# A change to a kernel

A Trainium2 kernel in raw Bass. Each change is traced through the code before it is run; then its result is given, and at the end why.

## The inputs

From the reference program:

~~~python
kernel_name = 'mk_hybrid_d1_jaxref_r4_c8ff23'
~~~

The reference program's inputs, by name, type and shape:

~~~text
L0_attn_a_x: float32 [2, 2048, 512]
L0_attn_a_conv_w: float32 [3, 512, 384]
L0_attn_a_conv_b: float32 [384]
L0_attn_a_wq: float32 [128, 8, 64]
L0_attn_a_bq: float32 [8, 64]
L0_attn_a_wk: float32 [128, 8, 64]
L0_attn_a_bk: float32 [8, 64]
L0_attn_a_wv: float32 [128, 8, 64]
L0_attn_a_bv: float32 [8, 64]
L0_attn_a_wo: float32 [8, 64, 128]
L0_attn_a_bo: float32 [128]
L0_attn_a_proj_w: float32 [128, 512]
L0_attn_a_proj_b: float32 [512]
L0_attn_b_Wq: float32 [512, 512]
L0_attn_b_Wk: float32 [512, 512]
L0_attn_b_Wv: float32 [512, 512]
L0_attn_b_Wo: float32 [512, 512]
L0_ffn_A: float32 [8, 64, 512]
L0_ffn_B: float32 [8, 512, 64]
L0_ffn_Wr: float32 [8, 512]
L0_ffn_br: float32 [8]
~~~

## The kernel

This version passes the check below. Parts that the changes do not touch are left out, as marked.

~~~python
import concourse.bass as bass
from concourse import mybir
from contextlib import ExitStack
fp32 = mybir.dt.float32
f32r = mybir.dt.float32r
ALU = mybir.AluOpType
ACT = mybir.ActivationFunctionType
AX = mybir.AxisListType
P = 128
D = 512
KT = D // P
TOKENS = 4096
BATCH = 2
T = TOKENS // BATCH
CHUNK = 512
TT = CHUNK // P
# ... lines 17 to 22 left out
A_SCALE = A_DIM ** -0.5
EXPERTS, RANK = 8, 64
B_HEADS, B_DIM = 16, 32
TQ = T // P
B_SCALE = T ** -0.5
# ... lines 28 to 33 left out
def product(pe, out, stationary, moving, at, mv, first, last):
    pe.matmul(out, stationary.high[at], moving.high[mv], start=first, stop=False)
    pe.matmul(out, stationary.low[at], moving.high[mv], start=False, stop=False)
    return pe.matmul(out, stationary.high[at], moving.low[mv], start=False, stop=last)
def load_weights(nc, weights, others=()):
    with ExitStack() as ctx:
        raw = [ctx.enter_context(nc.sbuf_tensor(f"{n}_raw", list(s.high.shape), fp32)) for n, _, s in weights]
        arrived = [ctx.enter_context(nc.semaphore(f"{n}_arrived")) for n, _, _ in weights]
        others_in = ctx.enter_context(nc.semaphore("others_in"))
        weight_high = ctx.enter_context(nc.semaphore("weight_high"))
        block = ctx.enter_context(nc.Block())
        @block.sync
        def _(sp):
            for (_, view, _), tile, sem in zip(weights, raw, arrived):
                sp.dma_start(tile[:], view).then_inc(sem, 16)
            for tile, view in others:
                sp.dma_start(tile, view).then_inc(others_in, 16)
            if others:
                sp.wait_ge(others_in, 16 * len(others))
        @block.scalar
        def _(act):
            for (_, _, split), tile, sem in zip(weights, raw, arrived):
                act.wait_ge(sem, 16)
                act.activation(split.high[:], tile[:], ACT.Copy).then_inc(weight_high, 1)
        @block.vector
        def _(dve):
# ... lines 60 to 65 stand in the diff
            return ctx.enter_context(nc.sbuf_tensor(f"{name}_{tag}", shape, fp32))
        def sem(name):
            return ctx.enter_context(nc.semaphore(f"{name}_{tag}"))
        self.x = sbuf("x", [P, TT, D])
        self.xn = sbuf("xn", [P, TT, D])
        self.stats = sbuf("stats", [P, TT, 6])
        self.moments = sbuf("moments", [P, TT, 2])
        self.var_eps = sbuf("var_eps", [P, TT])
        self.rstd = sbuf("rstd", [P, TT])
        self.eps = sbuf("eps", [P, TT])
# ... lines 76 to 79 left out
        self.norm_steps = sem("norm_steps")
        self.xn_ready = sem("xn_ready")
        self.constants_set = sem("constants_set")
    def load(self, sp, view, i):
        sp.wait_ge(self.xn_ready, i)
        sp.dma_start(self.x[:], view[bass.ds(i * CHUNK, CHUNK), :].rearrange("(t p) d -> p t d", p=P)).then_inc(
            self.x_loaded, 16
        )
    def take_moments(self, dve, i):
# ... lines 89 to 93 left out
        dve.wait_ge(self.constants_set, 2)
# ... lines 95 to 98 left out
    def set_constants(self, pool):
        pool.memset(self.minus_half[:], -0.5).then_inc(self.constants_set, 1)
        pool.memset(self.eps[:], EPS).then_inc(self.constants_set, 1)
        pool.wait_ge(self.constants_set, 2)
    def apply(self, pool, i):
        pool.wait_ge(self.moments_ready, i + 1)
        pool.tensor_tensor(self.var_eps[:], self.moments[:, :, 1], self.eps[:], ALU.add).then_inc(self.norm_steps, 1)
        pool.tensor_tensor(
            self.xn[:], self.x[:], self.moments[:, :, 0:1].broadcast_to([P, TT, D]), ALU.subtract
        ).then_inc(self.norm_steps, 1)
        pool.wait_ge(self.norm_steps, 3 * i + 1)
        pool.tensor_tensor(self.rstd[:], self.var_eps[:], self.minus_half[:], ALU.pow).then_inc(self.norm_steps, 1)
        pool.wait_ge(self.norm_steps, 3 * i + 3)
        pool.tensor_tensor(
            self.xn[:], self.xn[:], self.rstd[:].rearrange("p (t a) -> p t a", a=1).broadcast_to([P, TT, D]), ALU.mult
        ).then_inc(self.xn_ready, 1)
def all_but_last(engine, body):
    with engine.Fori(0, CHUNKS - 1) as i:
        body(i, False)
    body(CHUNKS - 1, True)
def turn(pe, bank, source, columns, identity):
    for t in range(TT):
        last = pe.transpose(bank[:, t * P : (t + 1) * P], source[:, t, columns], identity[:])
    return last
def tile(n):
    return slice(n * P, (n + 1) * P)
def conv_attention(nc, x_in, x_out, w):
    with ExitStack() as ctx:
        def sbuf(name, shape, dt=fp32):
            return ctx.enter_context(nc.sbuf_tensor(f"{name}_a", shape, dt))
        def sem(name):
            return ctx.enter_context(nc.semaphore(f"{name}_a"))
# ... lines 131 to 134 left out
        identity = sbuf("identity", [P, P])
# ... lines 136 to 167 left out
        banks = ctx.enter_context(nc.psum_tensor("banks_a", [P, BANKS, CHUNK], fp32))
# ... lines 169 to 171 left out
        exp_done, sums_inverted, probs_ready = sem("exp_done"), sem("sums_inverted"), sem("probs_ready")
        residual_loaded, residual_ready, stored = sem("residual_loaded"), sem("residual_ready"), sem("stored")
# ... lines 174 to 190 left out
        def _(sp):
            def chunk(i, last):
                sp.wait_ge(stored, 16 * i)
# ... lines 194 to 201 left out
                ).then_inc(stored, 16)
            norm.load(sp, x_in, 0)
            all_but_last(sp, chunk)
            sp.wait_ge(stored, 16 * CHUNKS)
# ... lines 206 to 230 left out
        def _(pe):
            with pe.Fori(0, CHUNKS) as i:
# ... lines 233 to 241 left out
                for k in range(KT):
                    turn(pe, fill(X0 + k), norm.xn, tile(k), identity).then_inc(bank_filled, 1)
# ... lines 244 to 253 left out
                for what, j in order:
                    e = j % 2
                    if what == "q":
                        out = fill(Q[j], CONV0)
                        product(pe, out, wq, qkv[0], (slice(None), tile(j)), slice(None), True, True).then_inc(bank_filled, 1)
                    elif what == "k":
                        out = fill(K[j], CONV0 + 1)
                        product(pe, out, wk, qkv[1], (slice(None), tile(j)), slice(None), True, True).then_inc(bank_filled, 1)
                    elif what == "v":
                        for t in range(TT):
                            out = fill(V0 + t, CONV0 + 2)
                            product(pe, out, qkv[2], wv, (slice(None), tile(t)), slice(None), True, True).then_inc(bank_filled, 1)
                    elif what == "s":
                        for h in range(2):
                            out = fill(S[j] + h, K[j])
                            rows = slice(64 * h, 64 * h + 64)
# ... lines 270 to 272 left out
                    elif what == "t":
                        for h in range(2):
                            out = fill(PT[j] + h)
                            pe.wait_ge(probs_ready, 2 * PAIRS * i + 2 * j + h + 1)
                            turn(pe, out, probs[e][h], slice(0, P), identity).then_inc(bank_filled, 1)
# ... lines 278 to 290 left out
                for t in range(TT):
                    out = fill(OUT0 + t, MIX)
                    product(pe, out, mixT, proj, (slice(None), tile(t)), slice(None), True, True).then_inc(bank_filled, 1)
        @block.scalar
        def _(act):
            act.wait_ge(halo_cleared, 2)
            with act.Fori(0, CHUNKS) as i:
# ... lines 298 to 313 left out
                for what, j in order:
# ... lines 315 to 322 left out
                    elif what == "s":
                        for h in range(2):
                            act.wait_ge(peak_ready, 2 * PAIRS * i + 2 * j + h + 1)
                            for t in range(TT):
                                last = act.activation(
                                    probs[e][h][:, t, :], masked[h][:, t, :], ACT.Exp, bias=minus_peak[e][h][:, t : t + 1],
                                    scale=A_SCALE, accum_out=sums[e][h][:, t : t + 1],
# ... lines 330 to 334 left out
                    else:
                        for h in range(2):
                            rows = slice(64 * h, 64 * h + 64)
# ... lines 338 to 340 left out
        def _(dve):
            dve.wait_ge(halo_cleared, 2)
            norm.take_moments(dve, 0)
            def chunk(i, last_chunk):
# ... lines 345 to 368 left out
                for what, j in order:
# ... lines 370 to 396 left out
                    else:
                        for h in range(2):
                            rows = slice(64 * h, 64 * h + 64)
# ... lines 400 to 408 left out
def routed_experts(nc, x_in, x_out, w, tag):
    with ExitStack() as ctx:
        def sbuf(name, shape, dt=fp32):
            return ctx.enter_context(nc.sbuf_tensor(f"{name}_{tag}", shape, dt))
        def sem(name):
            return ctx.enter_context(nc.semaphore(f"{name}_{tag}"))
# ... lines 415 to 417 left out
        identity = sbuf("identity", [P, P])
# ... lines 419 to 433 left out
        exps = sbuf("exps", [P, TT, EXPERTS])
# ... lines 435 to 437 left out
        first = sbuf("first", [P, TT])
# ... lines 439 to 443 left out
        banks = ctx.enter_context(nc.psum_tensor(f"banks_{tag}", [P, BANKS, CHUNK], fp32))
        bank_filled, high_ready, bank_drained = sem("bank_filled"), sem("high_ready"), sem("bank_drained")
        router_filled, gate_steps, exp_done = sem("router_filled"), sem("gate_steps"), sem("exp_done")
        residual_loaded, stored = sem("residual_loaded"), sem("stored")
        RING, X0, H0, HT0, OUT0, TILES = 4, 0, 4, 8, 12, 16
        LOGITS = RING
        GATE_STEPS = 9
# ... lines 451 to 520 left out
        def _(dve):
            norm.take_moments(dve, 0)
            def chunk(i, last_chunk):
# ... lines 524 to 530 left out
                at = GATE_STEPS * i
# ... lines 532 to 536 left out
                dve.wait_ge(gate_steps, at + 1)
                dve.tensor_reduce(peak[:], logits[:], AX.X, ALU.max).then_inc(gate_steps, 1)
                dve.wait_ge(gate_steps, at + 2)
                dve.tensor_tensor(shifted[:], logits[:], over_experts(peak[:]), ALU.subtract).then_inc(gate_steps, 1)
                dve.wait_ge(gate_steps, at + 3)
# ... lines 542 to 544 left out
                dve.wait_ge(gate_steps, at + 4)
                dve.tensor_reduce(first[:], ranked[:], AX.X, ALU.max).then_inc(gate_steps, 1)
                dve.wait_ge(gate_steps, at + 5)
                dve.tensor_tensor(chosen[:], ranked[:], over_experts(first[:]), ALU.is_equal).then_inc(gate_steps, 1)
                dve.wait_ge(exp_done, i + 1)
                dve.tensor_reduce(total[:], exps[:], AX.X, ALU.add).then_inc(gate_steps, 1)
                dve.wait_ge(gate_steps, at + 7)
                dve.reciprocal(weight[:], total[:]).then_inc(gate_steps, 1)
                dve.wait_ge(gate_steps, at + 8)
# ... lines 554 to 556 left out
                dve.wait_ge(gate_steps, at + 9)
# ... lines 558 to 575 left out
def project_qkv(nc, x_in, qT, kT, v, w):
    with ExitStack() as ctx:
        def sbuf(name, shape, dt=fp32):
            return ctx.enter_context(nc.sbuf_tensor(f"{name}_p", shape, dt))
        def sem(name):
            return ctx.enter_context(nc.semaphore(f"{name}_p"))
        weights = [Split(sbuf, n, [P, KT, D]) for n in ("Wq", "Wk", "Wv")]
        identity = sbuf("identity", [P, P])
# ... lines 584 to 589 left out
        values = sbuf("values", [P, TT, D])
        banks = ctx.enter_context(nc.psum_tensor("banks_p", [P, BANKS, CHUNK], fp32))
# ... lines 592 to 595 left out
        HEAD_PAIRS = B_HEADS // 2
# ... lines 597 to 599 left out
        def _(sp):
            with sp.Fori(0, BATCH) as b:
                with sp.Fori(0, CHUNKS_PER_SEQUENCE) as c:
                    i = b * CHUNKS_PER_SEQUENCE + c
                    for at, dst, src, done in ((Q0, qT, outT[0], queries_stored), (K0, kT, outT[1], keys_stored)):
                        sp.wait_ge(bank_drained, TILES * i + at + KT)
                        for half, part in ((0, src.high), (1, src.low)):
                            for k in range(KT):
# ... lines 608 to 610 left out
                                ).then_inc(done, 16)
# ... lines 612 to 633 left out
        def _(pe):
            with pe.Fori(0, CHUNKS) as i:
# ... lines 636 to 640 left out
                for k in range(KT):
                    turn(pe, fill(X0 + k), norm.xn, tile(k), identity).then_inc(bank_filled, 1)
# ... lines 643 to 654 left out
        def _(act):
            with act.Fori(0, CHUNKS) as i:
                for at, split, done in ((X0, xT, None), (Q0, outT[0], queries_stored), (K0, outT[1], keys_stored)):
                    if done is not None:
                        act.wait_ge(done, 2 * KT * 16 * i)
                    for k in range(KT):
                        act.wait_ge(bank_filled, TILES * i + at + k + 1)
                        act.activation(split.high[:, k, :], banks[:, (at + k) % BANKS, :], ACT.Copy).then_inc(high_ready, 1)
        @block.vector
        def _(dve):
            norm.take_moments(dve, 0)
            def chunk(i, last_chunk):
                for at, split, done in ((X0, xT, None), (Q0, outT[0], queries_stored), (K0, outT[1], keys_stored)):
                    if done is not None:
                        dve.wait_ge(done, 2 * KT * 16 * i)
                    for k in range(KT):
                        dve.wait_ge(high_ready, SPLITS * i + at + k + 1)
# ... lines 672 to 677 left out
                for t in range(TT):
                    dve.wait_ge(bank_filled, TILES * i + V0 + t + 1)
                    dve.tensor_copy(values[:, t, :], banks[:, (V0 + t) % BANKS, :]).then_inc(bank_drained, 1)
            all_but_last(dve, chunk)
HEAD_PAIRS = B_HEADS // 2
PAIR_DIM = 2 * B_DIM
WITH_SUM = B_DIM + 1
def sum_later_values(nc, v, later, w):
    with ExitStack() as ctx:
        def sbuf(name, shape, dt=fp32):
            return ctx.enter_context(nc.sbuf_tensor(f"{name}_s", shape, dt))
        def sem(name):
            return ctx.enter_context(nc.semaphore(f"{name}_s"))
        values = sbuf("values", [P, TQ, D])
        rest = sbuf("rest", [P, TQ, D])
        sums = sbuf("sums", [P, TQ, D])
        after = sbuf("after", [P, P])
        ones = sbuf("ones", [P, P])
        banks = ctx.enter_context(nc.psum_tensor("banks_s", [P, BANKS, D], fp32))
        values_loaded, constants_loaded, ones_set = sem("values_loaded"), sem("constants_loaded"), sem("ones_set")
        rest_ready, bank_filled, bank_drained, stored = sem("rest_ready"), sem("bank_filled"), sem("bank_drained"), sem("stored")
        block = ctx.enter_context(nc.Block())
        def by_pair(a, b, t):
            return a[bass.ds(b * HEAD_PAIRS, HEAD_PAIRS), tile(t), :].rearrange("g p c -> p g c")
        @block.sync
        def _(sp):
            sp.dma_start(after[:], w["after"]).then_inc(constants_loaded, 16)
            with sp.Fori(0, BATCH) as b:
                sp.wait_ge(bank_filled, TQ * b)
                for t in reversed(range(TQ)):
                    sp.dma_start(
                        values[:, t, :].rearrange("p (g c) -> p g c", c=PAIR_DIM), by_pair(v, b, t)
                    ).then_inc(values_loaded, 16)
                sp.wait_ge(bank_drained, TQ * (b + 1))
                for t in range(TQ):
                    sp.dma_start(
                        by_pair(later, b, t), sums[:, t, :].rearrange("p (g c) -> p g c", c=PAIR_DIM)
                    ).then_inc(stored, 16)
            sp.wait_ge(stored, 16 * TQ * BATCH)
        @block.gpsimd
        def _(pool):
# ... lines 719 to 721 left out
            with pool.Fori(0, BATCH) as b:
                pool.wait_ge(bank_filled, TQ * b)
                pool.wait_ge(values_loaded, 16 * TQ * (b + 1))
                for t in reversed(range(TQ - 1)):
                    pool.wait_ge(rest_ready, (TQ - 1) * b + TQ - 2 - t)
                    pool.tensor_tensor(rest[:, t, :], rest[:, t + 1, :], values[:, t + 1, :], ALU.add).then_inc(rest_ready, 1)
        @block.tensor
        def _(pe):
            pe.wait_ge(constants_loaded, 16)
            pe.wait_ge(ones_set, 2)
            with pe.Fori(0, BATCH) as b:
                pe.wait_ge(values_loaded, 16 * TQ * (b + 1))
                for n, t in enumerate(reversed(range(TQ))):
# ... lines 735 to 737 left out
                    pe.matmul(banks[:, n % BANKS, :], after[:], values[:, t, :], start=True, stop=False)
                    pe.matmul(banks[:, n % BANKS, :], ones[:], rest[:, t, :], start=False, stop=True).then_inc(bank_filled, 1)
        @block.scalar
        def _(act):
            with act.Fori(0, BATCH) as b:
                act.wait_ge(stored, 16 * TQ * b)
                for n, t in enumerate(reversed(range(TQ))):
                    act.wait_ge(bank_filled, TQ * b + n + 1)
                    act.activation(sums[:, t, :], banks[:, n % BANKS, :], ACT.Copy).then_inc(bank_drained, 1)
def causal_product_attention(nc, qT, kT, v, later, context, w):
    with ExitStack() as ctx:
        def sbuf(name, shape, dt=fp32):
            return ctx.enter_context(nc.sbuf_tensor(f"{name}_b", shape, dt))
        def sem(name):
            return ctx.enter_context(nc.semaphore(f"{name}_b"))
        ROWS = 3 * B_DIM
        PEAK_ROW = ROWS
        QC = T // CHUNK
        GPAIRS = BATCH * HEAD_PAIRS
        units = [(c, j) for c in range(QC) for j in range(TT * c + TT)]
        UNITS = len(units)
# ... lines 759 to 777 stand in the diff
        later_part = [sbuf(f"later_part{e}", [P, TQ, 2, WITH_SUM]) for e in range(2)]
        exps = [sbuf(f"exps{n}", [P, 2, CHUNK]) for n in range(KEPT)]
        identity = sbuf("identity", [P, P])
        upto = sbuf("upto", [P, P])
        since = sbuf("since", [P, P])
        scratch = [sbuf(f"scratch{n}", [P, P]) for n in range(2)]
        piece_peaks = sbuf("piece_peaks", [P, 2, TQ, 6])
        peaks = sbuf("peaks", [P, 2, TQ])
        minus_peaks = sbuf("minus_peaks", [P, 2 * TQ], f32r)
        minus_peaks_T = sbuf("minus_peaks_T", [2 * TQ, P], f32r)
        later_weight = sbuf("later_weight", [P, 2, TQ])
        sumsT = sbuf("sumsT", [P, CHUNK])
        numerator = sbuf("numerator", [P, TT, 2, WITH_SUM])
# ... lines 791 to 800 stand in the diff
        later_weight_ready, later_part_ready = sem("later_weight_ready"), sem("later_part_ready")
        scores_filled, exp_done, diagonal_masked = sem("scores_filled"), sem("exp_done"), sem("diagonal_masked")
        products_done, sums_copied, chunk_turned, norm_steps, chunk_out = (
# ... lines 804 to 830 stand in the diff
                        sp.dma_start(
                            dst[:, :, h, 0:B_DIM],
                            src[g, :, h * B_DIM : (h + 1) * B_DIM].rearrange("(t p) c -> p t c", p=P),
                        ).then_inc(done, 16)
            def load_peak_rows(e, g):
# ... lines 836 to 860 stand in the diff
            for e in range(2):
# ... lines 862 to 871 stand in the diff
            for h in range(2):
                pool.tensor_copy(later_values[:, :, h, B_DIM], counts[:]).then_inc(counts_set, 1)
            pool.wait_ge(counts_set, 2)
            def weigh_later(e, g):
                pool.wait_ge(later_loaded, 16 * VALUE_LOADS * (g + 1))
                pool.wait_ge(later_weight_ready, g + 1)
                pool.tensor_tensor(
                    later_part[e][:], later_values[:],
# ... lines 880 to 914 stand in the diff
                pe.transpose(banks[0 : 2 * TQ, 0, 0:P], minus_peaks[:].bitcast(fp32), identity[:]).then_inc(peaks_turned, 1)
# ... lines 916 to 994 stand in the diff
                before = min(CHUNK, P * i - CHUNK * k)
                dve.wait_ge(piece_filled, PIECES * g + n + 1)
                if before:
                    last = dve.tensor_reduce(piece_peaks[:, h, i, k : k + 1], banks[:, n % 2, 0:before], AX.X, ALU.max)
                if k == i // TT and before:
                    last = dve.tensor_tensor_reduce(
                        scratch[n % 2][:], banks[:, n % 2, before : before + P], upto[:], 1.0, -BIG, ALU.mult, ALU.max,
                        piece_peaks[:, h, i, 4:5],
                    )
                elif k == i // TT:
                    dve.tensor_tensor(scratch[n % 2][:], banks[:, n % 2, 0:P], upto[:], ALU.mult).then_inc(blocks_masked, 1)
                    dve.wait_ge(blocks_masked, 2 * QC * g + h * QC + k + 1)
                    last = dve.tensor_reduce(piece_peaks[:, h, i, 4:5], scratch[n % 2][:], AX.X, ALU.max)
                last.then_inc(piece_taken, 1)
            def finish_peaks(g):
# ... lines 1010 to 1056 stand in the diff
            return ctx.enter_context(nc.sbuf_tensor(f"{name}_o", shape, dt))
        def sem(name):
            return ctx.enter_context(nc.semaphore(f"{name}_o"))
        wo = Split(sbuf, "Wo", [P, KT, D])
        identity = sbuf("identity", [P, P])
        load_weights(nc, [("Wo", w["Wo"].rearrange("(k p) n -> p k n", p=P), wo)], [(identity[:], w["identity"])])
        mixed = [sbuf(f"mixed{e}", [P, TT, D]) for e in range(2)]
        result = [sbuf(f"result{e}", [P, TT, D]) for e in range(2)]
        mixedT = Split(sbuf, "mixedT", [P, KT, CHUNK])
        banks = ctx.enter_context(nc.psum_tensor("banks_o", [P, BANKS, CHUNK], fp32))
        bank_filled, high_ready, bank_drained = sem("bank_filled"), sem("high_ready"), sem("bank_drained")
        context_loaded = [sem(f"context_loaded{e}") for e in range(2)]
        residual_loaded = [sem(f"residual_loaded{e}") for e in range(2)]
        stored = [sem(f"stored{e}") for e in range(2)]
# ... lines 1071 to 1075 left out
        def _(sp):
            with sp.Fori(0, BATCH) as b:
                with sp.Fori(0, ROUNDS_PER_SEQUENCE) as c:
                    r = b * ROUNDS_PER_SEQUENCE + c
                    for e in range(2):
                        sp.wait_ge(bank_filled, TILES * 2 * r)
                        for t in range(TT):
                            sp.dma_start(
                                mixed[e][:, t, :].rearrange("p (g c) -> p g c", c=PAIR_DIM),
                                context[
                                    bass.ds(b * HEAD_PAIRS, HEAD_PAIRS), bass.ds(c * 2 * CHUNK + e * CHUNK + t * P, P), :
                                ].rearrange("g p c -> p g c"),
                            ).then_inc(context_loaded[e], 16)
                        sp.wait_ge(stored[e], 16 * r)
                        sp.dma_start(
                            result[e][:], x_in[bass.ds(r * 2 * CHUNK + e * CHUNK, CHUNK), :].rearrange("(t p) d -> p t d", p=P)
                        ).then_inc(residual_loaded[e], 16)
        @block.gpsimd
        def _(pool):
            with pool.Fori(0, ROUNDS) as r:
                for e in range(2):
                    pool.wait_ge(bank_drained, TILES * 2 * r + TILES * (e + 1))
                    pool.dma_start(
                        x_out[bass.ds(r * 2 * CHUNK + e * CHUNK, CHUNK), :].rearrange("(t p) d -> p t d", p=P), result[e][:]
                    ).then_inc(stored[e], 16)
            for e in range(2):
                pool.wait_ge(stored[e], 16 * ROUNDS)
        @block.tensor
        def _(pe):
            with pe.Fori(0, ROUNDS) as r:
                for e in range(2):
                    at = r * (2 * TILES) + e * TILES
                    pe.wait_ge(context_loaded[e], 16 * TT * (r + 1))
                    for k in range(KT):
                        pe.wait_ge(bank_drained, at)
                        turn(pe, banks[:, X0 + k, :], mixed[e], tile(k), identity).then_inc(bank_filled, 1)
                    for t in range(TT):
                        pe.wait_ge(bank_drained, at + KT)
                        for k in range(KT):
                            last = product(
                                pe, banks[:, OUT0 + t, :], mixedT, wo, (slice(None), k, tile(t)), (slice(None), k),
# ... lines 1117 to 1141 left out
def hybrid_block(nc, w, x, out):
# ... lines 1143 to 1145 left out
    qT, kT = (scratch(n, [2, BATCH * D, T]) for n in ("qT", "kT"))
    v, later, context = (scratch(n, [BATCH * HEAD_PAIRS, T, PAIR_DIM]) for n in ("v", "later", "context"))
# ... lines 1148 to 1195 left out
~~~

## The check

Each version is built for the chip and then run in the instruction-level simulator with its race detector on. The run must end, and the outputs must be finite and agree with the reference within bounds. A version can fail by a data race, a semaphore race, a deadlock, NaN or inf, wrong values, a read of memory that it has not written, or a refusal by the build. The simulator fills memory that was never written with NaN and refuses most reads of bytes that still belong to an earlier tile.

## Change 1, to the kernel above

~~~diff
--- before.py
+++ after.py
@@ -60,6 +60,9 @@
             for n, ((_, _, split), tile) in enumerate(zip(weights, raw)):
                 dve.wait_ge(weight_high, n + 1)
                 dve.tensor_tensor(split.low[:], tile[:], split.high[:].bitcast(fp32), ALU.subtract)
+def wait_for(engine, semaphore, value):
+    if not isinstance(value, int) or value > 0:
+        engine.wait_ge(semaphore, value)
 class Norm:
     def __init__(self, nc, ctx, tag):
         def sbuf(name, shape):
@@ -759,19 +762,19 @@
         pieces = [(h, i, k) for h in range(2) for i in range(TQ) for k in range(i // TT + 1)]
         PIECES = len(pieces)
         LAG = 2
-        PIECE_FROM, PIECE_TO = 6, 36
+        PIECE_TO = 36
         PEAKS_AT = PIECE_TO + 1
-        TURN_LAG = 2
+        TURN_LAG = 3
         KEPT = 4
         DIAGONALS = TQ
         ends = [sum(TT * d + TT for d in range(c + 1)) - 1 for c in range(QC)]
         NORM_STEPS = 2
         def pieces_at(u):
             def before(u):
-                return PIECES * min(max(u - PIECE_FROM, 0), PIECE_TO - PIECE_FROM) // (PIECE_TO - PIECE_FROM)
+                return PIECES * min(u, PIECE_TO) // PIECE_TO
             return range(before(u), before(u + 1))
-        queries = [[sbuf(f"queries{e}{h}", [P, T], f32r) for h in range(2)] for e in range(2)]
-        keys = [[sbuf(f"keys{e}{h}", [P, T], f32r) for h in range(2)] for e in range(2)]
+        queries = [sbuf(f"queries{e}", [P, 2, T], f32r) for e in range(2)]
+        keys = [sbuf(f"keys{e}", [P, 2, T], f32r) for e in range(2)]
         values = [sbuf(f"values{e}", [P, TQ, 2, WITH_SUM]) for e in range(2)]
         later_values = sbuf("later_values", [P, TQ, 2, WITH_SUM])
         counts = sbuf("counts", [P, TQ])
@@ -791,10 +794,11 @@
         over_sum = sbuf("over_sum", [P, TT, 2])
         out = sbuf("out", [P, TQ, 2, B_DIM])
         banks = ctx.enter_context(nc.psum_tensor("banks_b", [P, BANKS, CHUNK], fp32))
-        SCORES, PRODUCTS, TURNED = 2, 6, 7
+        SCORES, PRODUCTS = 2, 6
         constants_loaded, constants_set, counts_loaded = sem("constants_loaded"), sem("constants_set"), sem("counts_loaded")
         counts_set = sem("counts_set")
-        heads_loaded = [sem(f"heads_loaded{h}") for h in range(2)]
+        queries_loaded = [sem(f"queries_loaded{c}") for c in range(QC)]
+        keys_loaded = [sem(f"keys_loaded{c}") for c in range(QC)]
         values_loaded, later_loaded = sem("values_loaded"), sem("later_loaded")
         piece_filled, piece_taken, peaks_taken, peaks_negated = sem("piece_filled"), sem("piece_taken"), sem("peaks_taken"), sem("peaks_negated")
         peaks_turned, peaks_copied, peak_rows_loaded = sem("peaks_turned"), sem("peaks_copied"), sem("peak_rows_loaded")
@@ -804,27 +808,49 @@
             sem("products_done"), sem("sums_copied"), sem("chunk_turned"), sem("norm_steps"), sem("chunk_out"))
         stored, blocks_masked = sem("stored"), sem("blocks_masked")
         block = ctx.enter_context(nc.Block())
-        HEAD_LOADS, VALUE_LOADS = 6, 2
-        def for_pairs(engine, step):
-            with engine.Fori(0, GPAIRS // 2 - 1) as r:
-                step(0, r * 2, True)
-                step(1, r * 2 + 1, True)
-            step(0, GPAIRS - 2, True)
-            step(1, GPAIRS - 1, False)
+        PARTS = 3
+        VALUE_LOADS = 2
+        TAIL = LAG + TURN_LAG + 1
+        def for_pairs(engine, at, rounds=(GPAIRS - 2) // 2):
+            def step(e, g, first=False):
+                for u in range(UNITS):
+                    if u < TAIL and not first:
+                        at(1 - e, g - 1, UNITS + u)
+                    at(e, g, u)
+            step(0, 0, first=True)
+            with engine.Fori(0, rounds) as r:
+                step(1, r * 2 + 1)
+                step(0, r * 2 + 2)
+            for g in range(2 * rounds + 1, GPAIRS):
+                step(g % 2, g)
+            for u in range(TAIL):
+                at(1, GPAIRS - 1, UNITS + u)
+        def is_last(g):
+            return isinstance(g, int) and g == GPAIRS - 1
         def query_start(c, j):
             return max(CHUNK * c, P * j)
+        def is_diagonal(u):
+            c, j = units[u]
+            return j >= TT * c
+        def diagonals(u):
+            return sum(is_diagonal(n) for n in range(u + 1))
         @block.sync
         def _(sp):
             for dst, name in ((identity, "identity"), (upto, "upto"), (since, "since")):
                 sp.dma_start(dst[:], w[name]).then_inc(constants_loaded, 16)
             sp.dma_start(counts[:], w["later_counts"]).then_inc(counts_loaded, 16)
-            def load_heads(e, g):
-                for h in range(2):
-                    rows = bass.ds(g * PAIR_DIM + h * B_DIM, B_DIM)
-                    for n, (qpart, kpart) in enumerate(((0, 0), (1, 0), (0, 1))):
-                        at = slice(n * B_DIM, (n + 1) * B_DIM)
-                        sp.dma_start(queries[e][h][at, :].bitcast(fp32), qT[qpart, rows, :]).then_inc(heads_loaded[h], 16)
-                        sp.dma_start(keys[e][h][at, :].bitcast(fp32), kT[kpart, rows, :]).then_inc(heads_loaded[h], 16)
+            def load_chunk(e, g, c, tiles, view, done, halves):
+                for n, half in enumerate(halves):
+                    sp.dma_start(
+                        tiles[e][n * B_DIM : (n + 1) * B_DIM, :, c * CHUNK : (c + 1) * CHUNK].bitcast(fp32),
+                        view[half, bass.ds(g * PAIR_DIM, PAIR_DIM), c * CHUNK : (c + 1) * CHUNK].rearrange(
+                            "(h r) t -> r h t", h=2
+                        ),
+                    ).then_inc(done[c], 16)
+            def load_queries(e, g, c):
+                load_chunk(e, g, c, queries, qT, queries_loaded, (0, 1, 0))
+            def load_keys(e, g, c):
+                load_chunk(e, g, c, keys, kT, keys_loaded, (0, 0, 1))
             def load_values(e, g):
                 for dst, src, done in ((values[e], v, values_loaded), (later_values, later, later_loaded)):
                     for h in range(2):
@@ -836,25 +862,37 @@
                 sp.wait_ge(peaks_copied, g + 1)
                 for h in range(2):
                     sp.dma_start(
-                        queries[e][h][PEAK_ROW : PEAK_ROW + 1, :].bitcast(fp32).rearrange("a (t p) -> a t p", p=P),
+                        queries[e][PEAK_ROW : PEAK_ROW + 1, h, :].bitcast(fp32).rearrange("a (t p) -> a t p", p=P),
                         minus_peaks_T[h * TQ : (h + 1) * TQ, :].bitcast(fp32),
                     ).then_inc(peak_rows_loaded, 16)
-            load_heads(0, 0)
-            load_values(0, 0)
+            for e in range(2):
+                for c in range(QC):
+                    load_queries(e, e, c)
+                    load_keys(e, e, c)
+                if e == 0:
+                    load_values(0, 0)
             load_peak_rows(0, 0)
-            def step(e, g, has_next):
-                if has_next:
-                    sp.wait_ge(scores_filled, UNITS * g)
-                    load_heads(1 - e, g + 1)
-                    sp.wait_ge(products_done, UNITS * g)
+            def at(e, g, u):
+                if u == LAG and not is_last(g):
+                    wait_for(sp, products_done, UNITS * g)
                     sp.wait_ge(later_part_ready, g + 1)
                     load_values(1 - e, g + 1)
+                if u == PEAKS_AT and not is_last(g):
                     load_peak_rows(1 - e, g + 1)
-                sp.wait_ge(chunk_out, QC * (g + 1))
-                sp.dma_start(
-                    context[g, :, :].rearrange("(t p) c -> p t c", p=P), out[:].rearrange("p t h c -> p t (h c)")
-                ).then_inc(stored, 16)
-            for_pairs(sp, step)
+                if not isinstance(g, int) or g < GPAIRS - 2:
+                    for c in range(QC):
+                        if u == ends[c] + 1:
+                            sp.wait_ge(scores_filled, UNITS * g + ends[c] + 1)
+                            load_queries(e, g + 2, c)
+                        if u == ends[QC - 2] + 1 + TT * (c + 1):
+                            sp.wait_ge(scores_filled, UNITS * g + ends[QC - 2] + 1 + TT * (c + 1))
+                            load_keys(e, g + 2, c)
+                if u == UNITS + LAG + TURN_LAG:
+                    sp.wait_ge(chunk_out, QC * (g + 1))
+                    sp.dma_start(
+                        context[g, :, :].rearrange("(t p) c -> p t c", p=P), out[:].rearrange("p t h c -> p t (h c)")
+                    ).then_inc(stored, 16)
+            for_pairs(sp, at, (GPAIRS - 2) // 2 - 1)
             sp.wait_ge(stored, 16 * GPAIRS)
         @block.gpsimd
         def _(pool):
@@ -862,10 +900,10 @@
                 pool.memset(values[e][:, :, :, B_DIM:], 1.0).then_inc(constants_set, 1)
             pool.memset(sumsT[:], 0.0).then_inc(constants_set, 1)
             pool.memset(piece_peaks[:], 0.0).then_inc(constants_set, 1)
-            for n, (e, h) in enumerate(((0, 0), (0, 1), (1, 0), (1, 1))):
-                pool.wait_ge(constants_set, 4 + n)
-                pool.memset(keys[e][h][PEAK_ROW : PEAK_ROW + 1, :].bitcast(fp32), 1.0).then_inc(constants_set, 1)
-            pool.wait_ge(constants_set, 8)
+            for e in range(2):
+                pool.wait_ge(constants_set, 4 + e)
+                pool.memset(keys[e][PEAK_ROW : PEAK_ROW + 1, :, :].bitcast(fp32), 1.0).then_inc(constants_set, 1)
+            pool.wait_ge(constants_set, 6)
             pool.memset(piece_peaks[:, :, TQ - 1, 5:6], -BIG).then_inc(constants_set, 1)
             pool.wait_ge(constants_loaded, 16 * 3)
             pool.wait_ge(counts_loaded, 16)
@@ -880,35 +918,33 @@
                     later_weight[:].rearrange("p h (t a) -> p t h a", a=1).broadcast_to([P, TQ, 2, WITH_SUM]), ALU.mult,
                 ).then_inc(later_part_ready, 1)
             weigh_later(0, 0)
-            def step(e, g, has_next):
-                diagonal = 0
-                for u, (c, j) in enumerate(units):
-                    if j >= TT * c:
-                        pool.wait_ge(exp_done, UNITS * g + u + 1)
-                        block_ = exps[u % KEPT][:, :, 0:P]
-                        pool.tensor_tensor(
-                            block_, block_, since[:].rearrange("p (a q) -> p a q", a=1).broadcast_to([P, 2, P]), ALU.mult
-                        ).then_inc(diagonal_masked, 1)
-                        diagonal += 1
-                    if u == PEAKS_AT and has_next:
-                        weigh_later(1 - e, g + 1)
-            for_pairs(pool, step)
+            def at(e, g, u):
+                if u < UNITS and is_diagonal(u):
+                    pool.wait_ge(exp_done, UNITS * g + u + 1)
+                    corner = exps[u % KEPT][:, :, 0:P]
+                    pool.tensor_tensor(
+                        corner, corner, since[:].rearrange("p (a q) -> p a q", a=1).broadcast_to([P, 2, P]), ALU.mult
+                    ).then_inc(diagonal_masked, 1)
+                if u == PEAKS_AT and not is_last(g):
+                    wait_for(pool, chunk_out, QC * g)
+                    weigh_later(1 - e, g + 1)
+            for_pairs(pool, at)
         @block.tensor
         def _(pe):
             pe.wait_ge(constants_loaded, 16 * 3)
-            pe.wait_ge(constants_set, 9)
+            pe.wait_ge(constants_set, 7)
             def piece(e, g, n):
                 h, i, k = pieces[n]
-                if (i, k) == (0, 0):
-                    pe.wait_ge(heads_loaded[h], 16 * HEAD_LOADS * (g + 1))
+                if h == 0 and i % TT == 0 and k == 0:
+                    pe.wait_ge(queries_loaded[i // TT], 16 * PARTS * (g + 1))
+                    pe.wait_ge(keys_loaded[i // TT], 16 * PARTS * (g + 1))
                 if n == 0:
-                    pe.wait_ge(peaks_copied, g)
-                if n >= 2:
-                    pe.wait_ge(piece_taken, PIECES * g + n - 1)
+                    wait_for(pe, peaks_copied, g)
+                wait_for(pe, piece_taken, PIECES * g + n - 1)
                 width = min(CHUNK, P * (i + 1) - CHUNK * k)
                 pe.matmul(
-                    banks[:, n % 2, 0:width], queries[e][h][0:ROWS, tile(i)],
-                    keys[e][h][0:ROWS, CHUNK * k : CHUNK * k + width], start=True, stop=True,
+                    banks[:, n % 2, 0:width], queries[e][0:ROWS, h, tile(i)],
+                    keys[e][0:ROWS, h, CHUNK * k : CHUNK * k + width], start=True, stop=True,
                 ).then_inc(piece_filled, 1)
             def turn_peaks(g):
                 pe.wait_ge(peaks_negated, g + 1)
@@ -916,79 +952,86 @@
             for n in range(PIECES):
                 piece(0, 0, n)
             turn_peaks(0)
-            def step(e, g, has_next):
-                diagonal = 0
-                for u in range(UNITS + LAG + TURN_LAG + 1):
-                    for c, end in enumerate(ends):
-                        if u == end + LAG + TURN_LAG:
-                            pe.wait_ge(sums_copied, QC * g + c + 1)
-                            pe.wait_ge(chunk_out, QC * g + c)
-                            for t in range(TT):
-                                last = pe.transpose(banks[:, TURNED, tile(t)], sumsT[:, tile(t)], identity[:])
-                            last.then_inc(chunk_turned, 1)
-                    if u < UNITS:
-                        c, j = units[u]
-                        if has_next:
-                            for n in pieces_at(u):
-                                piece(1 - e, g + 1, n)
-                            if u == PEAKS_AT:
-                                turn_peaks(g + 1)
-                        if u == 0:
-                            pe.wait_ge(peak_rows_loaded, 32 * (g + 1))
-                        pe.wait_ge(exp_done, UNITS * g + max(u - 1, 0))
-                        q0 = query_start(c, j)
-                        width = CHUNK * (c + 1) - q0
-                        for h in range(2):
-                            last = pe.matmul(
-                                banks[:, SCORES + 2 * (u % 2) + h, 0:width], keys[e][h][0 : ROWS + 1, tile(j)],
-                                queries[e][h][0 : ROWS + 1, q0 : q0 + width], start=True, stop=True,
-                            )
-                        last.then_inc(scores_filled, 1)
-                    if LAG <= u < UNITS + LAG:
-                        n = u - LAG
-                        c, j = units[n]
-                        pe.wait_ge(exp_done, UNITS * g + n + 1)
-                        if n == 0:
-                            pe.wait_ge(values_loaded, 16 * VALUE_LOADS * (g + 1))
-                        if j >= TT * c:
-                            diagonal += 1
-                            pe.wait_ge(diagonal_masked, DIAGONALS * g + diagonal)
-                        if j == 0:
-                            pe.wait_ge(sums_copied, QC * g + c)
-                        width = CHUNK * (c + 1) - query_start(c, j)
-                        for h in range(2):
-                            last = pe.matmul(
-                                banks[64 * h : 64 * h + WITH_SUM, PRODUCTS, CHUNK - width :], values[e][:, j, h, :],
-                                exps[n % KEPT][:, h, 0:width], start=j == 0, stop=j == TT * c + TT - 1,
-                            )
-                        last.then_inc(products_done, 1)
-            for_pairs(pe, step)
+            def turn_sums(g, c):
+                pe.wait_ge(sums_copied, QC * g + c + 1)
+                for t in range(TT):
+                    last = pe.transpose(banks[:, PRODUCTS + c % 2, tile(t)], sumsT[:, tile(t)], identity[:])
+                last.then_inc(chunk_turned, 1)
+            def scores(e, g, u):
+                c, j = units[u]
+                if u == 0:
+                    pe.wait_ge(peak_rows_loaded, 32 * (g + 1))
+                wait_for(pe, exp_done, UNITS * g + u - 1)
+                q0 = query_start(c, j)
+                width = CHUNK * (c + 1) - q0
+                for h in range(2):
+                    last = pe.matmul(
+                        banks[:, SCORES + 2 * (u % 2) + h, 0:width], keys[e][0 : ROWS + 1, h, tile(j)],
+                        queries[e][0 : ROWS + 1, h, q0 : q0 + width], start=True, stop=True,
+                    )
+                last.then_inc(scores_filled, 1)
+            def products(e, g, u):
+                c, j = units[u]
+                pe.wait_ge(exp_done, UNITS * g + u + 1)
+                if u == 0:
+                    pe.wait_ge(values_loaded, 16 * VALUE_LOADS * (g + 1))
+                if is_diagonal(u):
+                    pe.wait_ge(diagonal_masked, DIAGONALS * g + diagonals(u))
+                if j == 0:
+                    wait_for(pe, chunk_out, QC * g + c - 1)
+                width = CHUNK * (c + 1) - query_start(c, j)
+                for h in range(2):
+                    last = pe.matmul(
+                        banks[64 * h : 64 * h + WITH_SUM, PRODUCTS + c % 2, CHUNK - width :], values[e][:, j, h, :],
+                        exps[u % KEPT][:, h, 0:width], start=j == 0, stop=j == TT * c + TT - 1,
+                    )
+                last.then_inc(products_done, 1)
+            def at(e, g, u):
+                for c, end in enumerate(ends):
+                    if u == end + LAG + TURN_LAG:
+                        turn_sums(g, c)
+                next_pieces = [] if u >= UNITS or is_last(g) else list(pieces_at(u))
+                for n in next_pieces[:1]:
+                    piece(1 - e, g + 1, n)
+                if u == PEAKS_AT and not is_last(g):
+                    turn_peaks(g + 1)
+                if u < UNITS:
+                    scores(e, g, u)
+                for n in next_pieces[1:2]:
+                    piece(1 - e, g + 1, n)
+                if LAG <= u < UNITS + LAG:
+                    products(e, g, u - LAG)
+                for n in next_pieces[2:]:
+                    piece(1 - e, g + 1, n)
+            for_pairs(pe, at)
         @block.scalar
         def _(act):
             def copy_peaks(g):
                 act.wait_ge(peaks_turned, g + 1)
-                act.wait_ge(peak_rows_loaded, 32 * g)
+                wait_for(act, peak_rows_loaded, 32 * g)
                 act.activation(minus_peaks_T[:], banks[0 : 2 * TQ, 0, 0:P], ACT.Copy).then_inc(peaks_copied, 1)
-                act.wait_ge(later_part_ready, g)
+                wait_for(act, later_part_ready, g)
                 act.activation(
                     later_weight[:].rearrange("p h t -> p (h t)"), minus_peaks[:].bitcast(fp32), ACT.Exp, scale=B_SCALE
                 ).then_inc(later_weight_ready, 1)
             copy_peaks(0)
-            def step(e, g, has_next):
-                for u, (c, j) in enumerate(units):
-                    act.wait_ge(scores_filled, UNITS * g + u + 1)
-                    act.wait_ge(products_done, UNITS * g + max(u + 1 - KEPT, 0))
-                    width = CHUNK * (c + 1) - query_start(c, j)
-                    at = SCORES + 2 * (u % 2)
-                    act.activation(
-                        exps[u % KEPT][:, :, 0:width], banks[:, at : at + 2, 0:width], ACT.Exp, scale=B_SCALE
-                    ).then_inc(exp_done, 1)
-                    if u == PEAKS_AT and has_next:
-                        copy_peaks(g + 1)
-            for_pairs(act, step)
+            def at(e, g, u):
+                if u >= UNITS:
+                    return
+                c, j = units[u]
+                act.wait_ge(scores_filled, UNITS * g + u + 1)
+                wait_for(act, products_done, UNITS * g + u + 1 - KEPT)
+                width = CHUNK * (c + 1) - query_start(c, j)
+                bank = SCORES + 2 * (u % 2)
+                act.activation(
+                    exps[u % KEPT][:, :, 0:width], banks[:, bank : bank + 2, 0:width], ACT.Exp, scale=B_SCALE
+                ).then_inc(exp_done, 1)
+                if u == PEAKS_AT and not is_last(g):
+                    copy_peaks(g + 1)
+            for_pairs(act, at)
         @block.vector
         def _(dve):
-            dve.wait_ge(constants_set, 9)
+            dve.wait_ge(constants_set, 7)
             dve.wait_ge(constants_loaded, 16 * 3)
             def take_piece(g, n):
                 h, i, k = pieces[n]
@@ -1010,47 +1053,50 @@
                 dve.wait_ge(piece_taken, PIECES * (g + 1))
                 dve.tensor_reduce(peaks[:], piece_peaks[:], AX.X, ALU.max).then_inc(peaks_taken, 1)
                 dve.wait_ge(peaks_taken, g + 1)
-                dve.wait_ge(later_weight_ready, g)
+                wait_for(dve, later_weight_ready, g)
                 dve.tensor_scalar(
                     minus_peaks[:], peaks[:].rearrange("p h t -> p (h t)"), -1.0, None, ALU.mult
                 ).then_inc(peaks_negated, 1)
             for n in range(PIECES):
                 take_piece(0, n)
             finish_peaks(0)
-            def step(e, g, has_next):
-                for u in range(UNITS + LAG + TURN_LAG + 1):
-                    if has_next and u < UNITS:
-                        for n in pieces_at(u):
-                            take_piece(g + 1, n)
-                        if u == PIECE_TO - 1:
-                            finish_peaks(g + 1)
-                    for c, end in enumerate(ends):
-                        if u == end + LAG:
-                            dve.wait_ge(products_done, UNITS * g + end + 1)
-                            dve.wait_ge(chunk_turned, QC * g + c)
-                            for h in range(2):
-                                rows = slice(64 * h, 64 * h + WITH_SUM)
-                                last = dve.tensor_copy(sumsT[rows, :], banks[rows, PRODUCTS, :])
-                            last.then_inc(sums_copied, 1)
-                        if u == end + LAG + TURN_LAG:
-                            done = QC * g + c
-                            if c == 0:
-                                dve.wait_ge(later_part_ready, g + 1)
-                                dve.wait_ge(stored, 16 * g)
-                            dve.wait_ge(chunk_turned, done + 1)
-                            dve.tensor_tensor(
-                                numerator[:],
-                                banks[:, TURNED, :].rearrange("p (t h c) -> p t h c", h=2, c=64)[:, :, :, 0:WITH_SUM],
-                                later_part[e][:, TT * c : TT * c + TT, :, :], ALU.add,
-                            ).then_inc(norm_steps, 1)
-                            dve.wait_ge(norm_steps, NORM_STEPS * done + 1)
-                            dve.reciprocal(over_sum[:], numerator[:, :, :, B_DIM]).then_inc(norm_steps, 1)
-                            dve.wait_ge(norm_steps, NORM_STEPS * done + 2)
-                            dve.tensor_tensor(
-                                out[:, TT * c : TT * c + TT, :, :], numerator[:, :, :, 0:B_DIM],
-                                over_sum[:].rearrange("p t (h a) -> p t h a", a=1).broadcast_to([P, TT, 2, B_DIM]), ALU.mult,
-                            ).then_inc(chunk_out, 1)
-            for_pairs(dve, step)
+            def copy_sums(g, c):
+                dve.wait_ge(products_done, UNITS * g + ends[c] + 1)
+                wait_for(dve, chunk_turned, QC * g + c)
+                for h in range(2):
+                    rows = slice(64 * h, 64 * h + WITH_SUM)
+                    last = dve.tensor_copy(sumsT[rows, :], banks[rows, PRODUCTS + c % 2, :])
+                last.then_inc(sums_copied, 1)
+            def normalise(e, g, c):
+                done = QC * g + c
+                if c == 0:
+                    dve.wait_ge(later_part_ready, g + 1)
+                    wait_for(dve, stored, 16 * g)
+                dve.wait_ge(chunk_turned, done + 1)
+                dve.tensor_tensor(
+                    numerator[:],
+                    banks[:, PRODUCTS + c % 2, :].rearrange("p (t h c) -> p t h c", h=2, c=64)[:, :, :, 0:WITH_SUM],
+                    later_part[e][:, TT * c : TT * c + TT, :, :], ALU.add,
+                ).then_inc(norm_steps, 1)
+                dve.wait_ge(norm_steps, NORM_STEPS * done + 1)
+                dve.reciprocal(over_sum[:], numerator[:, :, :, B_DIM]).then_inc(norm_steps, 1)
+                dve.wait_ge(norm_steps, NORM_STEPS * done + 2)
+                dve.tensor_tensor(
+                    out[:, TT * c : TT * c + TT, :, :], numerator[:, :, :, 0:B_DIM],
+                    over_sum[:].rearrange("p t (h a) -> p t h a", a=1).broadcast_to([P, TT, 2, B_DIM]), ALU.mult,
+                ).then_inc(chunk_out, 1)
+            def at(e, g, u):
+                if u < UNITS and not is_last(g):
+                    for n in pieces_at(u):
+                        take_piece(g + 1, n)
+                    if u == PIECE_TO - 1:
+                        finish_peaks(g + 1)
+                for c, end in enumerate(ends):
+                    if u == end + LAG:
+                        copy_sums(g, c)
+                    if u == end + LAG + TURN_LAG:
+                        normalise(e, g, c)
+            for_pairs(dve, at)
 def project_context(nc, context, x_in, x_out, w):
     with ExitStack() as ctx:
         def sbuf(name, shape, dt=fp32):
~~~

### Trace

1. Hunks in order.
 - `wait_for` skips integer waits of 0 or less.
 - Constants: `TURN_LAG` becomes 3, `PIECE_FROM` goes, and `pieces_at` starts at u = 0.
 - `queries` and `keys` become one `[P, 2, T]` tile per e.
 - `TURNED` goes; products and turned sums share banks `PRODUCTS + c % 2`.
 - `heads_loaded[h]` is replaced by `queries_loaded[c]` and `keys_loaded[c]`.
 - `for_pairs` interleaves the tail of pair g-1 with the start of pair g.
 - SP: chunked loads, two pairs ahead, with pairs 0 and 1 preloaded.
 - Pool: two keys memsets instead of four, so the total is 7; `weigh_later` gains a wait on `chunk_out`.
 - PE, ACT and DVE bodies become `at(e, g, u)` with helper functions.

2. Numbers. T = 2048, TQ = 16, QC = 4, TT = 4. UNITS = 4+8+12+16 = 40, ends = [3, 11, 23, 39], PIECES = 2·4·(1+2+3+4) = 80, GPAIRS = 16, TAIL = 2+3+1 = 6. `for_pairs` default rounds = 7: g = 0, then 1..14 in the loop, then 15. SP uses 6 rounds: g = 0, 1..12, then 13, 14, 15 as ints. Both cover every pair, and `is_last` is true only for int 15. SP needs ints for 14 and 15 because of `g < GPAIRS - 2`; both are ints there. Each e alternates with g correctly.

3. Storage and operands. `[P, 2, T]` holds the same bytes as two `[P, T]` tiles, so there is no space growth. The matmul operand `keys[e][0:ROWS, h, ...]` takes its partitions from dim 0, with a free step inside the row. The DMA view `"(h r) t -> r h t"` puts 32 rows on dim 0 and h in the free dimension, matching the destination `[32, 2, 512]`. The memset on partition 96 over `[1, 2, T]` is one instruction. Nothing illegal shows.

4. Constant counts. Pool: 2 values memsets + `sumsT` + `piece_peaks` = 4, two keys memsets make 6, the -BIG memset makes 7. PE and DVE wait for 7, which needs every increment. The keys memsets write row 96, which the loads (rows 0..95) never touch.

5. Product banks. Could chunk c's first product overwrite bank 6 + c%2 while chunk c-2 is still being normalised? `wait_for(pe, chunk_out, QC * g + c - 1)` runs at j == 0. For c = 2, g = 0 it waits for 1, meaning chunk 0 is normalised. For c = 0, g = 1 it waits for 3, meaning chunk 2 of pair 0; for c = 1 it waits for 4, chunk 3 of pair 0. The user of that bank has finished each time. `turn_sums` rewrites the bank only after `sums_copied`, and `sumsT` is rewritten only after `chunk_turned`. Closed.

6. Deadlock around the tail. At u = 4 of pair g, PE and DVE first handle index 44 of pair g-1, which is `end + LAG + TURN_LAG` = 39+5. PE meets the wait for chunk 3's normalise at u = 6 (unit 4, c = 1), after DVE's `normalise` at u = 4. DVE's `copy_sums` for c = 0 sits at u = 5 and needs products through unit 3, which PE issues at u = 5. Before that DVE takes the pieces of u = 5, two of them (11 and 12), and PE issues both before the products. No cycle.

7. Peaks. DVE finishes at u = 35, since `before(36)` = 80. PE turns at u = 37 before `scores`, ACT copies after unit 37, and SP issues the peak rows at u = 37, having waited for scores up to 40g+36 only. PE waits for the rows at u = 0 of the next pair. SP's remaining wait at index 40 needs 40g+40 scores, which do not depend on later SP work. Closed.

8. Overwrites of queries and keys two pairs ahead. Query chunk c is reloaded after `UNITS * g + ends[c] + 1` scores, its last reader. Key chunk c is reloaded after 24 + 4(c+1) scores: 28 covers tiles 0..3 of the last query chunk. The pieces of pair g ran a pair earlier. No overwrite hazard.

9. The new load semaphores. Each `load_queries(e, g, c)` issues three DMAs, each `.then_inc(done[c], 16)`, so 48 per pair. PE waits:
 `pe.wait_ge(queries_loaded[i // TT], 16 * PARTS * (g + 1))`.
 The semaphore is chosen by c only, not by e. Which pairs may be in flight on it together?

10. Prologue:
 `for e in range(2): for c in range(QC): load_queries(e, e, c); load_keys(e, e, c)`, with `load_values(0, 0)` after e == 0.
 No wait stands between e = 0 and e = 1; `load_values` itself only issues DMAs. The first SP wait is in `load_peak_rows(0, 0)`, afterwards. So `queries_loaded[0]` has three DMAs of pair 0 and three of pair 1 issued back to back, 96 increments possible, while `piece(0, 0, 0)` waits for 48. All eight semaphores have the same form.

11. Does the SP queue order close this? The Trainium skill's DMA page states that completion is not FIFO per issuing engine, and that two DMAs in flight sharing a semaphore can fill each other's count, so one semaphore per in-flight slot is needed. The 48 can therefore be partly made of pair 1's increments while pair 0's rows are still arriving. Nothing on PE or SP orders pair 1's issue after PE's wait for 48. The old code had one pair in flight per `heads_loaded[h]`: the next pair's loads followed `sp.wait_ge(scores_filled, UNITS * g)`, and pair 1 waited for `UNITS * 0` = 0.

12. Correction to step 11: with g = 0 that old wait was 0, but `load_peak_rows(0, 0)` with `peaks_copied` ≥ 1 stood before it, and that follows all of pair 0's pieces and their waits. So the old prologue was ordered, and the new one lost that order.

13. Steady state. Pair g+2's chunk 0 is loaded after 40g+4 scores; PE waited for pair g+1's chunk 0 at u = 0 with piece 0. Chunk 1 loads at u = 12, waited for at u = 2 (piece 4); chunk 2 is waited for at piece 12 (u = 5) and chunk 3 at piece 24 (u = 10 or 11), long before their reloads at 24 and 40. Keys reload later still. Only the prologue is unordered.

14. Other shared counts. `values_loaded` and `later_loaded` reload only after `later_part_ready` g+1 and `products_done` 40g. The latter follows PE's wait for the loads of pair g-1, and for pair g the values wait comes later. At g = 0, u = 2, `wait_for(sp, products_done, 0)` is skipped, so `values_loaded` for pair 1 is gated by `later_part_ready` ≥ 1 alone. Pool's wait there covers `later_loaded`, not `values_loaded`, yet SP at index 2 has waited for nothing on PE's `values_loaded` ≥ 32 at products unit 0. That is a second possible instance of the same fault, met later.

15. Weighing. Banks, peaks, overwrites and counts hold. The fault met first is PE's first wait, `queries_loaded[0]` ≥ 48, with pair 0's and pair 1's increments both outstanding: a wait that different increments can meet. It exists on every schedule, since no order is present in the program. Data hazards on the queries tile would only follow from it. The forecast is a semaphore race reported in the prologue of `causal_product_attention`.

Verdict before the run: it fails with a semaphore race (chance of passing: 8 in 100).

### Result

The version failed with a semaphore race.

~~~text
SemaphoreRace: SP (I-3214) increments semaphore 176:queries_loaded0_b from 48 to 64 and is not ordered after PE (I-3834)'s wait for it >= 48, which can be met by SP (I-3186) (incremented it to 16), SP (I-3187) (incremented it to 32), SP (I-3188) (incremented it to 48) and also by SP (I-3187) (incremented it to 32), SP (I-3188) (incremented it to 48) and this update: on hardware the wait may pass after either.
~~~

## Trying a fix

Steps 10 to 12 found it: I-3186 to I-3188 are pair 0's three DMAs on `queries_loaded0_b`, I-3214 is pair 1's first, and PE I-3834 is the wait for 48. Pair 1's loads must follow PE's pair 0 waits, which `peaks_copied` already proves to SP, for all eight semaphores.

~~~diff
--- before.py
+++ after.py
@@ -872,5 +872,5 @@
                 if e == 0:
                     load_values(0, 0)
-            load_peak_rows(0, 0)
+                    load_peak_rows(0, 0)
             def at(e, g, u):
                 if u == LAG and not is_last(g):
~~~

SP now passes `peaks_copied` >= 1, after all of pair 0's PE waits, before pair 1's loads. Nothing in pair 0's peaks needs pair 1, so no cycle appears. Counts and space stay. Step 14's `values_loaded` case is the main risk, but the passing kernel had it too: `later_part_ready` follows the `later` loads, issued behind the values loads over the same engines with strongly ordered increments. The restructured bodies could still hide a fault. Chance of passing: 85 in 100.

The patched version passed the check.

The run confirms that ordering pair 1's loads behind `peaks_copied` cures the race; it was not run on a chip. It adds more order than needed, and gives up the overlap of pair 1's loads with pair 0's loads and peak work. Later loads stay two pairs ahead. The forecast's "after all of pair 0's PE waits" is too wide: PE's pair 0 wait on `values_loaded` comes later, in `products`.

## Why change 1 failed

The deciding rule is in the message and on the DMA page of the Trainium skill: DMAs in flight together must not fill each other's count. An increment that the wait does not count is safe when it is ordered after the wait, or after the increments that the wait counted. Pair 1's first increment was ordered after neither.

Before the change, `load_peak_rows(0, 0)` stood ahead of pair 1's loads. The patch puts it there again.

A chip could be harmed: engines finish independently, and the skill page reports stale reads from such sharing. No chip run is shown.

The trace in hindsight. The trace's forecast was right. Steps 9 to 11 decided it, and step 12 correctly found what had protected the old prologue.

Step 7 is false in "SP's remaining wait at index 40": SP also waits on `chunk_out` at index 45 (40 + 2 + 3). Step 13 is false in "Keys reload later still": key chunk 3 reloads at 24 + 16 = 40, the same index as query chunk 3. Step 15 is false in calling `queries_loaded[0]` >= 48 "PE's first wait": the waits on `constants_loaded` and `constants_set` stand before it. None of these slips affects the cause.

Step 14's second doubt, pair 1's `values_loaded`, stands unchanged in the patched version, and the check did not report it. Likely the `later_loaded` wait behind `later_part_ready` orders it: those later DMAs share the queue and, at 128 partitions, all 16 engines, and the increment lands after earlier writes. Pair 1's increments then come after the increments that PE's values wait counts, which is enough even though PE's wait itself comes later.

To carry over. When a change prefetches a second buffer's DMAs before the first buffer's wait, check that the two sets do not increment one semaphore while both are in flight. Either give each in-flight buffer its own semaphore and recompute the wait counts, or order the second set's increments after the first one's wait, or after the increments which that wait counts.
